# A change to a kernel

A Trainium2 kernel in raw Bass. Each change is traced through the code before it is run; then its result is given, and at the end why.

## The inputs

From the reference program:

~~~python
kernel_name = 'mk_adaln_d1_jaxref_r8_5e3a0b'
~~~

The reference program's inputs, by name, type and shape:

~~~text
L0_attn_x: float32 [4, 1024, 128]
L0_attn_W_q: float32 [128, 128]
L0_attn_W_k: float32 [128, 128]
L0_attn_W_v: float32 [128, 128]
L0_attn_W_o: float32 [128, 128]
L0_ffn_sg: float32 [352, 128]
L0_ffn_su: float32 [352, 128]
L0_ffn_sd: float32 [128, 352]
L0_ffn_rg: float32 [7, 352, 128]
L0_ffn_ru: float32 [7, 352, 128]
L0_ffn_rd: float32 [7, 128, 352]
L0_ffn_wr: float32 [7, 128]
L0_ffn_rb: float32 [7]
L0_c: float32 [4, 128]
L0_wmod: float32 [128, 768]
~~~

## The kernel

This version passes the check below. Parts that the changes do not touch are left out, as marked.

~~~python
from contextlib import ExitStack
import numpy as np
import concourse.bass as bass
from concourse import mybir
F32 = mybir.dt.float32
BF16 = mybir.dt.bfloat16
F32R = mybir.dt.float32r
ALU = mybir.AluOpType
ACT = mybir.ActivationFunctionType
AX = mybir.AxisListType
B, S, D = 4, 1024, 128
NH, DK = 16, 8
HQ = 4
NG = NH // HQ
NQ = B * NG
T = 128
TB = S // T
NT = B * TB
CH = 512
NP = 3
KR = NP * NP * DK
KM = KR + NP
VW = 32
NE, NI = 7, 352
EX = NE + 1
IC = [(0, 128), (128, 128), (256, 96)]
EPS = 1e-5
SCALE = float(DK) ** -0.5
LOW = -3.0e38
CG = CH // T
STEPS = [(c, k, max(0, k - CG * c) * T) for c in range(S // CH) for k in range(CG * (c + 1))]
NS = len(STEPS)
PIECES = []
# ... lines 34 to 41 left out
NM = len(PIECES)
EARLY = NM // HQ
SLOTS = 3
STEP_COST, PIECE_COST = 60, 120
SHIFT_SLOT = (NS - 3) * SLOTS
RING = 3
# ... lines 48 to 58 left out
    plan, at = [], 0
# ... lines 60 to 73 left out
def adaln_block(nc, x_d, wq_d, wk_d, wv_d, wo_d, sw_g_d, sw_u_d, sw_d_d, wr_d, rb_d, c_d, wmod_d,
                cos_d, sin_d, eye_d, tri_d, out_d):
    KPART = [0, 1, 2, 0, 1]
    qs_d = nc.dram_tensor("q_parts_scratch", [NQ, NP, DK * HQ, S], BF16, kind="Internal").ap()
    ks_d = nc.dram_tensor("k_parts_scratch", [NQ, len(KPART), DK * HQ, S], BF16, kind="Internal").ap()
    ctx = ExitStack()
    with ctx:
        def sb(name, shape, dt=F32, at=None):
            return (at or ctx).enter_context(nc.sbuf_tensor(name, shape, dt))
        def sem(name):
            return ctx.enter_context(nc.semaphore(name))
        xs = sb("xs", [T, NT, D])
        eye = sb("eye", [128, 128])
        wo = sb("wo", [D, D])
        gate_a = sb("gate_a", [128, B, D])
# ... lines 89 to 91 left out
        o_all = sb("o_all", [T, NQ, TB, HQ * DK])
        stats = sb("stats", [T, NT, 6])
        mean = sb("mean", [T, NT])
        part_a = sb("part_a", [T, NT])
        part_b = sb("part_b", [T, NT])
        rstd = sb("rstd", [T, NT])
        rb = sb("rb", [128, NE])
        wr = sb("wr", [D, NE])
        xn = sb("xn", [T, 2, CG, D])
# ... lines 101 to 114 left out
        pre = ExitStack()
# ... lines 116 to 123 left out
        cos = sb("cos", [128, S], at=pre)
        sin = sb("sin", [128, S], at=pre)
        rot = sb("rot", [128, 3, CH], at=pre)
        qk_parts = sb("qk_parts", [128, 2, 2, NP, CH], BF16, at=pre)
# ... lines 128 to 130 left out
        moe = ctx
        h2_hi = sb("h2_hi", [D, NT * T], F32R, at=moe)
        h2_lo = sb("h2_lo", [D, NT * T], F32R, at=moe)
        w_raw = sb("w_raw", [D, 2, 2, NI], at=moe)
        w_hi = sb("w_hi", [D, EX, 2, NI], F32R, at=moe)
        w_lo = sb("w_lo", [D, EX, 2, NI], F32R, at=moe)
        wd = sb("wd", [128, EX, len(IC), D], at=moe)
        o_tile = sb("o_tile", [T, 2, CG, D], at=moe)
# ... lines 139 to 149 left out
        ps = ctx.enter_context(nc.psum_tensor("ps", [128, 8, CH], F32))
        s_in0 = sem("s_in0")
        s_in = sem("s_in")
        s_x = sem("s_x")
        s_link = sem("s_link")
# ... lines 155 to 159 left out
        s_var = sem("s_var")
        s_std = sem("s_std")
        s_seen_act, s_seen_pool, s_seen_dve = sem("s_seen_act"), sem("s_seen_pool"), sem("s_seen_dve")
        s_xn = sem("s_xn")
        s_tp = sem("s_tp")
        s_hT = sem("s_hT")
        s_qk = sem("s_qk")
        s_qk_free = sem("s_qk_free")
        s_v = sem("s_v")
        s_v_free = sem("s_v_free")
        s_xn_free = sem("s_xn_free")
        s_hT_free = sem("s_hT_free")
        s_parts = sem("s_parts")
        s_spill = [sem(f"s_spill{m}") for m in range(2)]
        s_fill = sem("s_fill")
        s_qk_in = [sem(f"s_qk_in{m}") for m in range(3)]
        s_ring = sem("s_ring")
# ... lines 177 to 186 left out
        s_otile = sem("s_otile")
        s_ot = sem("s_ot")
        s_oT = sem("s_oT")
        s_proj = sem("s_proj")
        s_x2 = sem("s_x2")
        s_var2 = sem("s_var2")
        s_std2 = sem("s_std2")
        s_xn2 = sem("s_xn2")
# ... lines 195 to 197 left out
        s_lg_free = sem("s_lg_free")
# ... lines 199 to 201 left out
        s_wraw = [sem(f"s_wraw{m}") for m in range(2)]
        s_wsplit = sem("s_wsplit")
# ... lines 204 to 212 left out
        def quad(i, r):
            return 3 * i + r
        def third(i, r):
            return i + r // 3
        FULL = ring_plan(True, True, True)
        FIRST = ring_plan(False, True, True)
        PRE = [("max", 0, p) for p in range(NM)] + [("shift", 0, None)] + [("max", 1, p) for p in range(EARLY)]
# ... lines 220 to 222 left out
        RL = len(FULL)
        assert RL % RING == 0
        def ring_base(i, r):
            if isinstance(i, int):
                n = quad(i, r)
                if n == 0:
                    return len(PRE)
                return R1 + RL * (min(n, NQ - 2 + 0) - 1) + (len(LAST1) if n >= NQ - 1 else 0) \
                    + (len(LAST0) if n >= NQ else 0)
            return quad(i, r) * RL + (R1 - RL)
        def ring_bank(i, r, k):
            if isinstance(i, int):
                return (ring_base(i, r) + k) % RING
            return (R1 + k) % RING
        def plan_of(i, r):
            if isinstance(i, int):
                n = quad(i, r)
                return {0: FIRST, NQ - 2: LAST1, NQ - 1: LAST0}.get(n, FULL)
            return FULL
        def quads(eng, body):
            body(0, 0)
            with eng.Fori(0, 4) as i:
                for r in (1, 2, 3):
                    body(i, r)
            for r in (1, 2, 3):
                body(4, r)
        @block.sync
        def _(sp):
            for dst, src in ((c_t[:], c_d), (wmod[:], wmod_d.rearrange("k (j f) -> k j f", j=6)),
                             (eye[:], eye_d)):
                sp.dma_start(dst, src).then_inc(s_in0, 16)
            xv = x_d.rearrange("(t p) d -> p t d", p=T)
            for b in range(B):
                sp.dma_start(xs[:, b * TB:(b + 1) * TB, :], xv[:, b * TB:(b + 1) * TB, :]).then_inc(s_x, 16)
            for dst, src in ((wq[:], wq_d.rearrange("j k m -> k j m")), (wk[:], wk_d.rearrange("j k m -> k j m")),
                             (wv[:], wv_d), (cos[:], cos_d), (sin[:], sin_d), (wo[:], wo_d), (tri[:], tri_d),
                             (wr[:], wr_d), (rb[:], rb_d[0:1, :].to_broadcast((128, NE)))):
                sp.dma_start(dst, src).then_inc(s_in, 16)
            with sp.Fori(0, B) as b:
                for u in range(2):
# ... lines 263 to 267 left out
            def load_quad(i, r):
                n, m = quad(i, r), r % 3
                q = qs_d[bass.ds(n, 1), :, :, :].rearrange("n p (d h) s -> (n p d) (h s)", h=HQ)
                k = ks_d[bass.ds(n, 1), :, :, :].rearrange("n p (d h) s -> (n p d) (h s)", h=HQ)
                w = NP * DK
                for j in range(NP):
                    sp.dma_start(qa[m][j * w:(j + 1) * w, :], q[0:w, :]).then_inc(s_qk_in[m], 16)
                    sp.dma_start(ka[m][j * w:(j + 1) * w, :], k[j * DK:j * DK + w, :]).then_inc(s_qk_in[m], 16)
            def load_shift(i, r):
                m = r % 3
                sp.wait_ge(s_mparts, quad(i, r) + 1)
                for p in range(NP):
                    sp.dma_start(qa[m][KR + p:KR + p + 1, :].rearrange("o (a t) -> o a t", t=T),
                                 mparts[m][:, p, :]).then_inc(s_m_in[m], 16)
# ... lines 282 to 287 left out
            def body(i, r):
                n = quad(i, r)
                if not (isinstance(i, int) and n + 2 >= NQ):
                    if not (isinstance(i, int) and n == 0):
                        sp.wait_ge(s_scores, n * (2 * NS))
                    load_quad(i, r + 2)
                if not (isinstance(i, int) and n + 1 >= NQ):
                    load_shift(i, r + 1)
            quads(sp, body)
            sp.wait_ge(s_ring_free, ring_base(0, NQ) + 1)
            for c, (i0, w) in enumerate(IC):
                sp.dma_start(wd[0:w, :, c, :], sw_d_d[:, i0:i0 + w, :].rearrange("e p h -> p e h")).then_inc(s_wd, 16)
            for e in range(EX):
                if e >= 2:
                    sp.wait_ge(s_wsplit, 2 * (e - 1))
                sp.dma_start(w_raw[:, e % 2, 0, :], sw_g_d[e, :, :]).then_inc(s_wraw[e % 2], 16)
                sp.dma_start(w_raw[:, e % 2, 1, :], sw_u_d[e, :, :]).then_inc(s_wraw[e % 2], 16)
            ov = out_d.rearrange("(t p) d -> p t d", p=T)
            with sp.Fori(0, B) as b:
                for u in range(2):
                    sp.wait_ge(s_res, b * 2 + u + 1)
                    sp.dma_start(ov[:, bass.ds(b * TB + u * CG, CG), :],
                                 xs[:, bass.ds(b * TB + u * CG, CG), :]).then_inc(s_out, 16)
            sp.wait_ge(s_out, 16 * 2 * B)
        @block.gpsimd
        def _(pool):
            for m in range(3):
                nc.gpsimd.memset(ka[m][64:KM, :], 1.0)
                last = nc.gpsimd.memset(qa[m][64:KM, :], 0.0)
            last.then_inc(s_fill, 1)
            pool.wait_ge(s_fill, 1)
            for m in range(3):
                nc.gpsimd.memset(v4[m][:], 0.0).then_inc(s_glink, 1)
            pool.wait_ge(s_glink, 3)
            for m in range(3):
                nc.gpsimd.memset(v4[m][:, :, :, DK:DK + 1], 1.0).then_inc(s_glink, 1)
            pool.wait_ge(s_glink, 6)
            def values(i, r):
                m = r % 3
                nc.gpsimd.tensor_copy(v4[m][:, :, :, 0:DK],
                                      v_all[:, bass.ds(quad(i, r), 1), :, :].rearrange("p n k (h d) -> p (n k) h d", h=HQ)
                                      ).then_inc(s_v4, 1)
            pool.wait_ge(s_v_free, 2 * B)
            values(0, 0)
            def body(i, r):
                n = quad(i, r)
                if not (isinstance(i, int) and n + 1 >= NQ):
                    if not (isinstance(i, int) and n == 0):
                        pool.wait_ge(s_pv, n * NS - (NS - 1))
                    values(i, r + 1)
                for s, (c, k, q0) in enumerate(STEPS):
                    if k < CG * c:
                        continue
                    pool.wait_ge(s_exp, n * (2 * NS) + 2 * (s + 1))
                    pool.sem_inc(s_seen_pool, 1)
                    p = probs[s % 4][:, :, 0:T]
                    nc.gpsimd.affine_select(out=p, in_=p, compare_op=ALU.is_ge, fill=0.0, base=0,
                                            pattern=[[0, HQ], [1, T]], channel_multiplier=-1).then_inc(s_mask, 1)
            quads(pool, body)
        @block.scalar
        def _(act):
            act.wait_ge(s_in0, 48)
            nc.scalar.activation(c_s[:], c_t[:], ACT.Silu).then_inc(s_csilu, 1)
            act.wait_ge(s_var, 1)
            nc.scalar.activation(rstd[:], rstd[:], ACT.Sqrt).then_inc(s_std, 1)
            act.wait_ge(s_mod, 1)
            with act.Fori(0, B) as b:
                for u in range(2):
                    n = b * 2 + u
                    act.wait_ge(s_tp, n + 1)
                    act.wait_ge(s_hT_free, n + 1)
                    act.sem_inc(s_seen_act, 1)
                    nc.scalar.activation(hT[:, u, :], ps[:, u, :], ACT.Identity, scale=mod1[:, 0, bass.ds(b, 1)],
                                         bias=mod1[:, 1, bass.ds(b, 1)]).then_inc(s_hT, 1)
                    act.wait_ge(s_v, n + 1)
                    act.sem_inc(s_seen_act, 1)
                    nc.scalar.activation(
                        v_all[:, bass.ds(b * NG, NG), u * CG:(u + 1) * CG, :].rearrange("p g j e -> p j g e"),
                        ps[:, 6 + u, :].rearrange("p (j g e) -> p j g e", j=CG, g=NG), ACT.Copy).then_inc(s_v_free, 1)
            def copy_out(i, r, c, k):
                n = quad(i, r)
                act.wait_ge(s_pv, n * NS + CG + c * 2 * CG)
                if not (isinstance(i, int) and n == 0):
                    j, q = (i, r) if c else (i, r - 1)
                    if isinstance(i, int):
                        j, q = 0, quad(i, q)
                    at = [x[1:] for x in plan_of(j, q)].index(("norm", -1, 1) if c else ("norm", 0, 0))
                    act.wait_ge(s_ring, ring_base(j, q) + (at + 1))
                nc.scalar.activation(outT[:, c, :], ps[:, 4, :], ACT.Copy).then_inc(s_outT, 1)
# ... lines 377 to 392 left out
            with act.Fori(0, B) as b:
                for u in range(2):
                    n = b * 2 + u
                    act.wait_ge(s_ot, n + 1)
                    nc.scalar.activation(oT[:, u, :], ps[:, u, :], ACT.Copy).then_inc(s_oT, 1)
            act.wait_ge(s_var2, 1)
            nc.scalar.activation(rstd[:], rstd[:], ACT.Sqrt).then_inc(s_std2, 1)
            with act.Fori(0, B) as b:
                for u in range(2):
                    n = b * 2 + u
                    act.wait_ge(s_tp2, n + 1)
                    act.wait_ge(s_lg_free, n + 1)
                    act.sem_inc(s_seen_act, 1)
                    nc.scalar.activation(hT[:, u, :], ps[:, 4 + u, :], ACT.Identity, scale=mod2[:, 0, bass.ds(b, 1)],
                                         bias=mod2[:, 1, bass.ds(b, 1)]).then_inc(s_hT2, 1)
            act.wait_ge(s_max7, 1)
            nc.scalar.activation(prob[:], logit[:], ACT.Exp).then_inc(s_exp7, 1)
            with act.Fori(0, B) as b:
                for u in range(2):
                    for e in range(EX):
                        for c, (i0, w) in enumerate(IC):
                            g = (b * 2 + u) * (EX * len(IC)) + e * len(IC) + c
                            act.wait_ge(s_gu, g + 1)
                            act.wait_ge(s_hid, g + 1)
                            nc.scalar.activation(sg[0:w, c, :], ps[0:w, 2 * c, :], ACT.Silu).then_inc(s_silu, 1)
        @block.vector
        def _(dve):
            chain = [0]
            def link(ins):
                chain[0] += 1
                ins.then_inc(s_link, 1)
                dve.wait_ge(s_link, chain[0])
            V = nc.vector
            dve.sem_inc(s_qk_free, 2)
            dve.sem_inc(s_xn_free, 2)
            dve.sem_inc(s_hT_free, 2)
# ... lines 429 to 433 left out
            def layernorm_stats(done, std):
                def tiles(t0):
                    for j in range(TB):
                        V.bn_stats(stats[:, bass.ds(t0 + j, 1), :].rearrange("p o s -> p (o s)"),
                                   xs[:, bass.ds(t0 + j, 1), :].rearrange("p o s -> p (o s)"))
                with dve.Fori(0, B) as b:
                    tiles(b * TB)
                m0, q0, m1, q1 = stats[:, :, 1], stats[:, :, 2], stats[:, :, 4], stats[:, :, 5]
                link(V.drain())
                link(V.tensor_tensor(mean[:], m0, m1, ALU.add))
                link(V.tensor_tensor(part_a[:], m0, m1, ALU.subtract))
                link(V.tensor_tensor(part_b[:], q0, q1, ALU.add))
                link(V.tensor_scalar(mean[:], mean[:], 0.5, None, ALU.mult))
                link(V.tensor_tensor(part_a[:], part_a[:], part_a[:], ALU.mult))
                link(V.tensor_scalar(part_b[:], part_b[:], 1.0 / D, EPS, ALU.mult, ALU.add))
                V.scalar_tensor_tensor(rstd[:], part_a[:], 0.25, part_b[:], ALU.mult, ALU.add).then_inc(done, 1)
                dve.wait_ge(std, 1)
                link(V.reciprocal(rstd[:], rstd[:]))
            dve.wait_ge(s_x, 16 * B)
            layernorm_stats(s_var, s_std)
# ... lines 454 to 468 left out
            base = chain[0]
            PER = 16
            with dve.Fori(0, B) as b:
                for u in range(2):
                    n = b * 2 + u
                    step = [0]
                    def ulink(ins):
                        step[0] += 1
                        ins.then_inc(s_link, 1)
                        dve.wait_ge(s_link, n * PER + (base + step[0]))
                    dve.wait_ge(s_xn_free, n + 1)
                    for j in range(CG):
                        t = b * TB + (u * CG + j)
                        last = V.tensor_scalar(xn[:, u, j, :], xs[:, bass.ds(t, 1), :].rearrange("p o d -> p (o d)"),
                                               mean[:, bass.ds(t, 1)], rstd[:, bass.ds(t, 1)],
                                               ALU.subtract, ALU.mult)
                    last.then_inc(s_xn, 1)
                    for w in range(2):
                        dve.wait_ge(s_qk, n * 2 + w + 1)
                        if w == 0:
                            dve.wait_ge(s_spill[u], b * (16 * (NP + len(KPART))) + 16)
                        part = [qk_parts[:, u, w, p, :] for p in range(NP)]
                        pb = 2 + 2 * w
                        V.tensor_tensor(rot[:, 0, :], ps[:, pb, :], cos[:, u * CH:(u + 1) * CH], ALU.mult)
                        ulink(V.tensor_tensor(rot[:, 1, :], ps[:, pb + 1, :], sin[:, u * CH:(u + 1) * CH], ALU.mult))
                        dve.sem_inc(s_qk_free, 1)
                        ulink(V.tensor_tensor(rot[:, 0, :], rot[:, 0, :], rot[:, 1, :], ALU.add))
                        ulink(V.tensor_copy(part[0], rot[:, 0, :]))
                        ulink(V.tensor_tensor(rot[:, 1, :], rot[:, 0, :], part[0], ALU.subtract))
                        ulink(V.tensor_copy(part[1], rot[:, 1, :]))
                        V.tensor_tensor(part[2], rot[:, 1, :], part[1], ALU.subtract).then_inc(s_parts, 1)
                        ulink(V.tensor_copy(rot[:, 2, 0:8], rot[:, 1, 0:8]))
                    while step[0] < PER:
                        step[0] += 1
                        dve.sem_inc(s_link, 1)
            chain[0] = base + PER * 2 * B
            def shift_parts(m, bank):
                part = [mparts[m][:, p, :] for p in range(NP)]
                neg = ps[0:HQ * TB, bank, 0:T]
                return [lambda: V.tensor_scalar(part[0], neg, -1.0, None, ALU.mult),
                        lambda: V.scalar_tensor_tensor(mrest[:], neg, -1.0, part[0], ALU.mult, ALU.subtract),
                        lambda: V.tensor_copy(part[1], mrest[:]),
                        lambda: V.tensor_tensor(part[2], mrest[:], part[1], ALU.subtract)]
            aux = chain[0]
            AUX = 7
# ... lines 514 to 550 left out
            def full_max(m):
                V.tensor_tensor(rowmax[m][:, :, CG:TB], rowmax[m][:, :, CG:TB], leftmax[m][:], ALU.max).then_inc(s_rowmax, 1)
# ... lines 553 to 606 left out
            chain[0] = lend + 2
            def tile_pair(b, u):
                return b * TB + u * CG
            base2 = chain[0]
            def by_tile(n, b, u):
                V.tensor_copy(o_tile[:, u, :, :].rearrange("p j (g e) -> p j g e", g=NG),
                              o_all[:, bass.ds(b * NG, NG), u * CG:(u + 1) * CG, :].rearrange("p g j e -> p j g e")
                              ).then_inc(s_otile, 1)
            dve.wait_ge(s_ring_free, ring_base(0, NQ) + 1)
            with dve.Fori(0, B) as b:
                for u in range(2):
                    n = b * 2 + u
                    by_tile(n, b, u)
                    dve.wait_ge(s_proj, n + 1)
                    V.tensor_tensor(att_o[:, u, :].rearrange("p (j d) -> p j d", j=CG),
                                    ps[:, 2 + u, :].rearrange("p (j d) -> p j d", j=CG),
                                    gate_a[:, bass.ds(b, 1), :].to_broadcast((T, CG, D)), ALU.mult).then_inc(s_link, 1)
                    dve.wait_ge(s_link, n + (base2 + 1))
                    xt = xs[:, bass.ds(tile_pair(b, u), CG), :]
                    V.tensor_tensor(xt, xt, att_o[:, u, :].rearrange("p (j d) -> p j d", j=CG),
                                    ALU.add).then_inc(s_x2, 1)
            chain[0] = base2 + 2 * B
            dve.wait_ge(s_x2, 2 * B)
            layernorm_stats(s_var2, s_std2)
            base3 = chain[0]
            with dve.Fori(0, B) as b:
                for u in range(2):
                    n = b * 2 + u
                    for j in range(CG):
                        t = b * TB + (u * CG + j)
                        if j == 0:
                            dve.wait_ge(s_lg_free, n + 1)
                        last = V.tensor_scalar(xn[:, u, j, :], xs[:, bass.ds(t, 1), :].rearrange("p o d -> p (o d)"),
                                               mean[:, bass.ds(t, 1)], rstd[:, bass.ds(t, 1)],
                                               ALU.subtract, ALU.mult)
                    last.then_inc(s_xn2, 1)
                    dve.wait_ge(s_hT2, n + 1)
                    cols = bass.ds(n * CH, CH)
                    V.tensor_copy(h2_hi[:, cols], hT[:, u, :]).then_inc(s_link, 1)
                    dve.wait_ge(s_link, n + (base3 + 1))
                    V.tensor_tensor(h2_lo[:, cols], hT[:, u, :], h2_hi[:, cols].bitcast(F32), ALU.subtract).then_inc(s_split2, 1)
                    dve.wait_ge(s_lg, n + 1)
                    V.tensor_tensor(logit[:, bass.ds(tile_pair(b, u), CG), :],
                                    ps[:, 6 + u, 0:CG * NE].rearrange("p (j e) -> p j e", j=CG),
                                    rb[:].unsqueeze(1).to_broadcast((T, CG, NE)), ALU.add).then_inc(s_lg_free, 1)
            chain[0] = base3 + 2 * B
            for e in range(EX):
                dve.wait_ge(s_wraw[e % 2], 32 * (e // 2 + 1))
                V.tensor_copy(w_hi[:, e, :, :], w_raw[:, e % 2, :, :]).then_inc(s_wsplit, 1)
                dve.wait_ge(s_wsplit, 2 * e + 1)
                V.tensor_tensor(w_lo[:, e, :, :], w_raw[:, e % 2, :, :], w_hi[:, e, :, :].bitcast(F32),
                                ALU.subtract).then_inc(s_wsplit, 1)
            dve.wait_ge(s_lg_free, 2 + 2 * B)
            link(V.tensor_reduce(rsum[:], logit[:], AX.X, ALU.max))
            V.tensor_tensor(logit[:], logit[:], rsum[:].unsqueeze(2).to_broadcast((T, NT, NE)), ALU.subtract).then_inc(s_max7, 1)
            dve.wait_ge(s_exp7, 1)
            link(V.reduce_sum(rsum[:], prob[:], AX.X))
# ... lines 664 to 693 left out
            def finish(b, u):
                n = b * 2 + u
                dve.wait_ge(s_dn_free, (n + 1) * EX + 2)
                V.tensor_tensor(acc[:, u, :, :], acc[:, u, :, :], gate_b[:, bass.ds(b, 1), :].to_broadcast((T, CG, D)),
                                ALU.mult).then_inc(s_link, 1)
                dve.wait_ge(s_link, n + (base4 + 1))
                xt = xs[:, bass.ds(tile_pair(b, u), CG), :]
                V.tensor_tensor(xt, xt, acc[:, u, :, :], ALU.add).then_inc(s_res, 1)
# ... lines 702 to 714 left out
        def _(pe):
            MM = nc.tensor.matmul
# ... lines 717 to 727 left out
            with pe.Fori(0, B) as b:
                for u in range(2):
                    n = b * 2 + u
                    pe.wait_ge(s_xn, n + 1)
                    pe.wait_ge(s_hT_free, n + 1)
                    for j in range(CG):
                        last = nc.tensor.transpose(ps[:, u, j * T:(j + 1) * T], xn[:, u, j, :], eye[:])
                    last.then_inc(s_tp, 1)
                    pe.wait_ge(s_hT, n + 1)
                    pe.sem_inc(s_xn_free, 1)
                    for w, mat in enumerate((wq, wk)):
                        pe.wait_ge(s_qk_free, n * 2 + w + 1)
# ... lines 740 to 745 left out
                    pe.wait_ge(s_v_free, n + 1)
                    pe.sem_inc(s_hT_free, 1)
            def piece(m, bank, what):
                h, q, k0, w, diag = PIECES[what]
                return MM(ps[:, bank, 0:w], qa[m][0:KR, h * S + q * T:h * S + (q + 1) * T],
                          ka[m][0:KR, h * S + k0:h * S + k0 + w], start=True, stop=True)
            def ring_write(i, r, bank, kind, off, what):
                m = (r + off) % 3
                if kind == "max":
                    if what == 0:
                        pe.wait_ge(s_qk_in[m], (third(i, r + off) + 1) * (2 * NP * 16))
                    last = piece(m, bank, what)
                elif kind == "shift":
                    pe.wait_ge(s_rowmax, quad(i, r + off) + 1)
                    last = nc.tensor.transpose(ps[0:HQ * TB, bank, 0:T],
                                               rowmax[m][:].rearrange("p h q -> p (h q)"), eye[:])
                else:
                    pe.wait_ge(s_outT, 2 * quad(i, r + off) + what + 1)
                    for j in range(CG):
                        last = nc.tensor.transpose(ps[:, bank, j * T:(j + 1) * T], outT[:, what, j * T:(j + 1) * T], eye[:])
                last.then_inc(s_ring, 1)
            for k, (kind, off, what) in enumerate(PRE):
# ... lines 768 to 792 left out
                def ring_entries(slot):
                    while ks[0] < len(plan) and plan[ks[0]][0] <= slot:
                        k = ks[0]
                        _, kind, off, what = plan[k]
                        pe.wait_ge(s_ring_free, rbase + (k + 1 - RING))
                        ring_write(i, r, 5 + ring_bank(i, r, k), kind, off, what)
                        ks[0] += 1
# ... lines 800 to 818 left out
            ring_write(5, 1, 5 + endbase % RING, "norm", -1, 1)
            pe.wait_ge(s_ring_free, ring_base(0, NQ) + 1)
            with pe.Fori(0, B) as b:
                for u in range(2):
                    n = b * 2 + u
                    pe.wait_ge(s_otile, n + 1)
                    for j in range(CG):
                        last = nc.tensor.transpose(ps[:, u, j * T:(j + 1) * T], o_tile[:, u, j, :], eye[:])
                    last.then_inc(s_ot, 1)
                    pe.wait_ge(s_oT, n + 1)
# ... lines 829 to 831 left out
                    pe.wait_ge(s_x2, n + 1)
            with pe.Fori(0, B) as b:
                for u in range(2):
                    n = b * 2 + u
                    pe.wait_ge(s_xn2, n + 1)
                    for j in range(CG):
                        last = nc.tensor.transpose(ps[:, 4 + u, j * T:(j + 1) * T], xn[:, u, j, :], eye[:])
                    last.then_inc(s_tp2, 1)
                    pe.wait_ge(s_hT2, n + 1)
                    for j in range(CG):
                        last = MM(ps[:, 6 + u, j * NE:(j + 1) * NE], hT[:, u, j * T:(j + 1) * T], wr[:], start=True, stop=True)
                    last.then_inc(s_lg, 1)
            pe.wait_ge(s_lg_free, 2 + 2 * B)
            pe.wait_ge(s_split2, 2 * B)
            pe.wait_ge(s_wsplit, 2 * EX)
            pe.wait_ge(s_wd, 16 * len(IC))
            def down(b, u, e):
                d = (b * 2 + u) * EX + e
                pe.wait_ge(s_hid, (d + 2) * len(IC))
                pe.wait_ge(s_dn_free, d + 1)
                for j in range(CG):
                    for c, (i0, w) in enumerate(IC):
                        last = MM(ps[:, 6 + e % 2, j * D:(j + 1) * D], hid[0:w, e % 2, c, j * T:(j + 1) * T],
                                  wd[0:w, e, c, :], start=(c == 0), stop=(c == len(IC) - 1))
                last.then_inc(s_dn, 1)
# ... lines 857 to 872 left out
_INS = ["x", "wq", "wk", "wv", "wo", "gate", "up", "down", "wr", "rb", "c", "wmod", "cos", "sin", "eye", "tri"]
def kernel(L0_attn_x, L0_attn_W_q, L0_attn_W_k, L0_attn_W_v, L0_attn_W_o, L0_ffn_sg, L0_ffn_su, L0_ffn_sd,
# ... lines 875 to 877 left out
    def rows(w, swap):
        w = np.asarray(w).reshape(NG, HQ, DK, D)
        if swap:
            w = w[:, :, [d ^ 1 for d in range(DK)], :]
        return w.transpose(0, 2, 1, 3).reshape(D, D).T
    def both(w):
        return np.stack([rows(w, False), rows(w, True)])
# ... lines 885 to 887 left out
    cos = np.cos(ang)[:, dim // 2].T
    sin = np.sin(ang)[:, dim // 2].T * np.where(dim % 2 == 0, -1.0, 1.0)[:, None]
    tri = np.zeros((T, CH), np.float32)
    tri[:, CH - T:] = np.where(np.arange(T)[None, :] > np.arange(T)[:, None], LOW, 0.0)
    def experts(shared, routed):
        return np.concatenate([np.asarray(shared)[None], np.asarray(routed)])
# ... lines 894 to 899 left out
        cos.astype(np.float32), sin.astype(np.float32), np.eye(128, dtype=np.float32), tri,
# ... lines 901 to 903 left out
    for name, a in zip(_INS, vals):
        a = np.ascontiguousarray(a)
        arrays[f"in_{name}"] = a
        args.append(nc.dram_tensor(f"in_{name}", a.shape, mybir.dt.from_np(a.dtype), kind="ExternalInput").ap())
    out = nc.dram_tensor("out", (B * S, D), F32, kind="ExternalOutput").ap()
# ... lines 909 to 912 left out
~~~

## The check

Each version is built for the chip and then run in the instruction-level simulator with its race detector on. The run must end, and the outputs must be finite and agree with the reference within bounds. A version can fail by a data race, a semaphore race, a deadlock, NaN or inf, wrong values, a read of memory that it has not written, or a refusal by the build. The simulator fills memory that was never written with NaN and refuses most reads of bytes that still belong to an earlier tile.

## Change 1, to the kernel above

~~~diff
--- before.py
+++ after.py
@@ -89,7 +89,8 @@
         gate_b = sb("gate_b", [128, B, D])
         mod1 = sb("mod1", [D, 2, B])
         mod2 = sb("mod2", [D, 2, B])
-        o_all = sb("o_all", [T, NQ, TB, HQ * DK])
+        xn = sb("xn", [T, NT, D])
+        o_all = xn[:].rearrange("p t d -> p (t d)").rearrange("p (n k e) -> p n k e", n=NQ, k=TB)
         stats = sb("stats", [T, NT, 6])
         mean = sb("mean", [T, NT])
         part_a = sb("part_a", [T, NT])
@@ -97,7 +98,6 @@
         rstd = sb("rstd", [T, NT])
         rb = sb("rb", [128, NE])
         wr = sb("wr", [D, NE])
-        xn = sb("xn", [T, 2, CG, D])
         hT = sb("hT", [D, 2, CH])
         att = ExitStack()
         v_all = sb("v_all", [T, NQ, TB, HQ * DK], at=att)
@@ -123,7 +123,7 @@
         mag = sb("mag", [128, 2, B * D], at=pre)
         cos = sb("cos", [128, S], at=pre)
         sin = sb("sin", [128, S], at=pre)
-        rot = sb("rot", [128, 3, CH], at=pre)
+        rot = sb("rot", [128, 2, 2, 2, CH], at=pre)
         qk_parts = sb("qk_parts", [128, 2, 2, NP, CH], BF16, at=pre)
         pre.close()
         probs = [sb(f"probs{m}", [T, HQ, CH], at=att) for m in range(4)]
@@ -135,7 +135,7 @@
         w_hi = sb("w_hi", [D, EX, 2, NI], F32R, at=moe)
         w_lo = sb("w_lo", [D, EX, 2, NI], F32R, at=moe)
         wd = sb("wd", [128, EX, len(IC), D], at=moe)
-        o_tile = sb("o_tile", [T, 2, CG, D], at=moe)
+        o_tile = sb("o_tile", [T, NT, D], at=moe)
         oT = sb("oT", [D, 2, CH], at=moe)
         att_o = sb("att_o", [T, 2, CH], at=moe)
         logit = sb("logit", [T, NT, NE], at=moe)
@@ -150,7 +150,7 @@
         ps = ctx.enter_context(nc.psum_tensor("ps", [128, 8, CH], F32))
         s_in0 = sem("s_in0")
         s_in = sem("s_in")
-        s_x = sem("s_x")
+        s_x = [sem(f"s_x_row{b}") for b in range(B)]
         s_link = sem("s_link")
         s_glink = sem("s_glink")
         s_csilu = sem("s_csilu")
@@ -164,11 +164,13 @@
         s_tp = sem("s_tp")
         s_hT = sem("s_hT")
         s_qk = sem("s_qk")
-        s_qk_free = sem("s_qk_free")
+        s_prod = sem("s_prod")
+        s_sum = sem("s_sum")
+        s_hi = sem("s_hi")
+        s_rest = sem("s_rest")
+        s_mid = sem("s_mid")
         s_v = sem("s_v")
         s_v_free = sem("s_v_free")
-        s_xn_free = sem("s_xn_free")
-        s_hT_free = sem("s_hT_free")
         s_parts = sem("s_parts")
         s_spill = [sem(f"s_spill{m}") for m in range(2)]
         s_fill = sem("s_fill")
@@ -188,6 +190,7 @@
         s_ot = sem("s_ot")
         s_oT = sem("s_oT")
         s_proj = sem("s_proj")
+        s_gated = sem("s_gated")
         s_x2 = sem("s_x2")
         s_var2 = sem("s_var2")
         s_std2 = sem("s_std2")
@@ -200,7 +203,8 @@
         s_max7 = sem("s_max7")
         s_exp7 = sem("s_exp7")
         s_wraw = [sem(f"s_wraw{m}") for m in range(2)]
-        s_wsplit = sem("s_wsplit")
+        s_whi = sem("s_whi")
+        s_wlo = sem("s_wlo")
         s_wd = sem("s_wd")
         s_gu = sem("s_gu")
         s_silu = sem("s_silu")
@@ -253,7 +257,7 @@
                 sp.dma_start(dst, src).then_inc(s_in0, 16)
             xv = x_d.rearrange("(t p) d -> p t d", p=T)
             for b in range(B):
-                sp.dma_start(xs[:, b * TB:(b + 1) * TB, :], xv[:, b * TB:(b + 1) * TB, :]).then_inc(s_x, 16)
+                sp.dma_start(xs[:, b * TB:(b + 1) * TB, :], xv[:, b * TB:(b + 1) * TB, :]).then_inc(s_x[b], 16)
             for dst, src in ((wq[:], wq_d.rearrange("j k m -> k j m")), (wk[:], wk_d.rearrange("j k m -> k j m")),
                              (wv[:], wv_d), (cos[:], cos_d), (sin[:], sin_d), (wo[:], wo_d), (tri[:], tri_d),
                              (wr[:], wr_d), (rb[:], rb_d[0:1, :].to_broadcast((128, NE)))):
@@ -299,7 +303,7 @@
                 sp.dma_start(wd[0:w, :, c, :], sw_d_d[:, i0:i0 + w, :].rearrange("e p h -> p e h")).then_inc(s_wd, 16)
             for e in range(EX):
                 if e >= 2:
-                    sp.wait_ge(s_wsplit, 2 * (e - 1))
+                    sp.wait_ge(s_wlo, e - 1)
                 sp.dma_start(w_raw[:, e % 2, 0, :], sw_g_d[e, :, :]).then_inc(s_wraw[e % 2], 16)
                 sp.dma_start(w_raw[:, e % 2, 1, :], sw_u_d[e, :, :]).then_inc(s_wraw[e % 2], 16)
             ov = out_d.rearrange("(t p) d -> p t d", p=T)
@@ -344,6 +348,10 @@
                     nc.gpsimd.affine_select(out=p, in_=p, compare_op=ALU.is_ge, fill=0.0, base=0,
                                             pattern=[[0, HQ], [1, T]], channel_multiplier=-1).then_inc(s_mask, 1)
             quads(pool, body)
+            for e in range(EX):
+                pool.wait_ge(s_whi, e + 1)
+                nc.gpsimd.tensor_tensor(w_lo[:, e, :, :], w_raw[:, e % 2, :, :], w_hi[:, e, :, :].bitcast(F32),
+                                        ALU.subtract).then_inc(s_wlo, 1)
         @block.scalar
         def _(act):
             act.wait_ge(s_in0, 48)
@@ -355,10 +363,17 @@
                 for u in range(2):
                     n = b * 2 + u
                     act.wait_ge(s_tp, n + 1)
-                    act.wait_ge(s_hT_free, n + 1)
                     act.sem_inc(s_seen_act, 1)
                     nc.scalar.activation(hT[:, u, :], ps[:, u, :], ACT.Identity, scale=mod1[:, 0, bass.ds(b, 1)],
                                          bias=mod1[:, 1, bass.ds(b, 1)]).then_inc(s_hT, 1)
+                for u in range(2):
+                    n = b * 2 + u
+                    for w in range(2):
+                        act.wait_ge(s_sum, n * 2 + w + 1)
+                        nc.scalar.activation(qk_parts[:, u, w, 0, :], rot[:, u, w, 0, :], ACT.Copy).then_inc(s_hi, 1)
+                    for w in range(2):
+                        act.wait_ge(s_rest, n * 2 + w + 1)
+                        nc.scalar.activation(qk_parts[:, u, w, 1, :], rot[:, u, w, 1, :], ACT.Copy).then_inc(s_mid, 1)
                     act.wait_ge(s_v, n + 1)
                     act.sem_inc(s_seen_act, 1)
                     nc.scalar.activation(
@@ -394,7 +409,13 @@
                 for u in range(2):
                     n = b * 2 + u
                     act.wait_ge(s_ot, n + 1)
+                    act.wait_ge(s_gated, n + 1)
                     nc.scalar.activation(oT[:, u, :], ps[:, u, :], ACT.Copy).then_inc(s_oT, 1)
+            def first_part(e):
+                act.wait_ge(s_wraw[e % 2], 32 * (e // 2 + 1))
+                nc.scalar.activation(w_hi[:, e, :, :], w_raw[:, e % 2, :, :], ACT.Copy).then_inc(s_whi, 1)
+            for e in range(EX // 2):
+                first_part(e)
             act.wait_ge(s_var2, 1)
             nc.scalar.activation(rstd[:], rstd[:], ACT.Sqrt).then_inc(s_std2, 1)
             with act.Fori(0, B) as b:
@@ -405,6 +426,8 @@
                     act.sem_inc(s_seen_act, 1)
                     nc.scalar.activation(hT[:, u, :], ps[:, 4 + u, :], ACT.Identity, scale=mod2[:, 0, bass.ds(b, 1)],
                                          bias=mod2[:, 1, bass.ds(b, 1)]).then_inc(s_hT2, 1)
+            for e in range(EX // 2, EX):
+                first_part(e)
             act.wait_ge(s_max7, 1)
             nc.scalar.activation(prob[:], logit[:], ACT.Exp).then_inc(s_exp7, 1)
             with act.Fori(0, B) as b:
@@ -423,21 +446,20 @@
                 ins.then_inc(s_link, 1)
                 dve.wait_ge(s_link, chain[0])
             V = nc.vector
-            dve.sem_inc(s_qk_free, 2)
-            dve.sem_inc(s_xn_free, 2)
-            dve.sem_inc(s_hT_free, 2)
+            dve.sem_inc(s_prod, 2)
+            dve.sem_inc(s_hT, 2)
+            dve.sem_inc(s_oT, 2)
+            dve.sem_inc(s_gated, 2)
             dve.sem_inc(s_lg_free, 2)
             dve.sem_inc(s_hid, len(IC))
             dve.sem_inc(s_dn_free, 2)
             for u in range(2):
                 dve.sem_inc(s_spill[u], 16)
-            def layernorm_stats(done, std):
-                def tiles(t0):
-                    for j in range(TB):
-                        V.bn_stats(stats[:, bass.ds(t0 + j, 1), :].rearrange("p o s -> p (o s)"),
-                                   xs[:, bass.ds(t0 + j, 1), :].rearrange("p o s -> p (o s)"))
-                with dve.Fori(0, B) as b:
-                    tiles(b * TB)
+            def tile_stats(t0, count):
+                for j in range(count):
+                    V.bn_stats(stats[:, bass.ds(t0 + j, 1), :].rearrange("p o s -> p (o s)"),
+                               xs[:, bass.ds(t0 + j, 1), :].rearrange("p o s -> p (o s)"))
+            def layernorm_scale(done, std):
                 m0, q0, m1, q1 = stats[:, :, 1], stats[:, :, 2], stats[:, :, 4], stats[:, :, 5]
                 link(V.drain())
                 link(V.tensor_tensor(mean[:], m0, m1, ALU.add))
@@ -449,8 +471,21 @@
                 V.scalar_tensor_tensor(rstd[:], part_a[:], 0.25, part_b[:], ALU.mult, ALU.add).then_inc(done, 1)
                 dve.wait_ge(std, 1)
                 link(V.reciprocal(rstd[:], rstd[:]))
-            dve.wait_ge(s_x, 16 * B)
-            layernorm_stats(s_var, s_std)
+            for b in range(B):
+                dve.wait_ge(s_x[b], 16)
+                tile_stats(b * TB, TB)
+            layernorm_scale(s_var, s_std)
+            def normalise(done):
+                with dve.Fori(0, B) as b:
+                    for j in range(TB):
+                        t = b * TB + j
+                        last = V.tensor_scalar(xn[:, bass.ds(t, 1), :].rearrange("p o d -> p (o d)"),
+                                               xs[:, bass.ds(t, 1), :].rearrange("p o d -> p (o d)"),
+                                               mean[:, bass.ds(t, 1)], rstd[:, bass.ds(t, 1)],
+                                               ALU.subtract, ALU.mult)
+                        if j % CG == CG - 1:
+                            last.then_inc(done, 1)
+            normalise(s_xn)
             link(V.tensor_copy(c_b[:], c_s[:].unsqueeze(2).to_broadcast((D, B, 128))))
             dve.sem_inc(s_cb, 1)
             dve.wait_ge(s_modps, 1)
@@ -466,42 +501,35 @@
                                             ALU.add, ALU.mult))
             dve.sem_inc(s_mod, 1)
             dve.wait_ge(s_in, 16 * 9)
-            base = chain[0]
-            PER = 16
             with dve.Fori(0, B) as b:
                 for u in range(2):
                     n = b * 2 + u
-                    step = [0]
-                    def ulink(ins):
-                        step[0] += 1
-                        ins.then_inc(s_link, 1)
-                        dve.wait_ge(s_link, n * PER + (base + step[0]))
-                    dve.wait_ge(s_xn_free, n + 1)
-                    for j in range(CG):
-                        t = b * TB + (u * CG + j)
-                        last = V.tensor_scalar(xn[:, u, j, :], xs[:, bass.ds(t, 1), :].rearrange("p o d -> p (o d)"),
-                                               mean[:, bass.ds(t, 1)], rstd[:, bass.ds(t, 1)],
-                                               ALU.subtract, ALU.mult)
-                    last.then_inc(s_xn, 1)
-                    for w in range(2):
+                    dve.wait_ge(s_spill[u], b * (16 * (NP + len(KPART))) + 16)
+                    part = [[qk_parts[:, u, w, p, :] for p in range(NP)] for w in range(2)]
+                    ra = [rot[:, u, w, 0, :] for w in range(2)]
+                    rb_ = [rot[:, u, w, 1, :] for w in range(2)]
+                    def products(w):
                         dve.wait_ge(s_qk, n * 2 + w + 1)
-                        if w == 0:
-                            dve.wait_ge(s_spill[u], b * (16 * (NP + len(KPART))) + 16)
-                        part = [qk_parts[:, u, w, p, :] for p in range(NP)]
-                        pb = 2 + 2 * w
-                        V.tensor_tensor(rot[:, 0, :], ps[:, pb, :], cos[:, u * CH:(u + 1) * CH], ALU.mult)
-                        ulink(V.tensor_tensor(rot[:, 1, :], ps[:, pb + 1, :], sin[:, u * CH:(u + 1) * CH], ALU.mult))
-                        dve.sem_inc(s_qk_free, 1)
-                        ulink(V.tensor_tensor(rot[:, 0, :], rot[:, 0, :], rot[:, 1, :], ALU.add))
-                        ulink(V.tensor_copy(part[0], rot[:, 0, :]))
-                        ulink(V.tensor_tensor(rot[:, 1, :], rot[:, 0, :], part[0], ALU.subtract))
-                        ulink(V.tensor_copy(part[1], rot[:, 1, :]))
-                        V.tensor_tensor(part[2], rot[:, 1, :], part[1], ALU.subtract).then_inc(s_parts, 1)
-                        ulink(V.tensor_copy(rot[:, 2, 0:8], rot[:, 1, 0:8]))
-                    while step[0] < PER:
-                        step[0] += 1
-                        dve.sem_inc(s_link, 1)
-            chain[0] = base + PER * 2 * B
+                        V.tensor_tensor(ra[w], ps[:, 2 + 2 * w, :], cos[:, u * CH:(u + 1) * CH], ALU.mult)
+                        V.tensor_tensor(rb_[w], ps[:, 3 + 2 * w, :], sin[:, u * CH:(u + 1) * CH],
+                                        ALU.mult).then_inc(s_prod, 1)
+                    def rotated(w):
+                        dve.wait_ge(s_prod, n * 2 + w + 3)
+                        V.tensor_tensor(ra[w], ra[w], rb_[w], ALU.add).then_inc(s_sum, 1)
+                    def rest(w):
+                        dve.wait_ge(s_hi, n * 2 + w + 1)
+                        V.tensor_tensor(rb_[w], ra[w], part[w][0], ALU.subtract).then_inc(s_rest, 1)
+                    def last_part(w):
+                        dve.wait_ge(s_mid, n * 2 + w + 1)
+                        V.tensor_tensor(part[w][2], rb_[w], part[w][1], ALU.subtract).then_inc(s_parts, 1)
+                    products(0)
+                    products(1)
+                    rotated(0)
+                    rotated(1)
+                    rest(0)
+                    rest(1)
+                    last_part(0)
+                    last_part(1)
             def shift_parts(m, bank):
                 part = [mparts[m][:, p, :] for p in range(NP)]
                 neg = ps[0:HQ * TB, bank, 0:T]
@@ -607,39 +635,31 @@
             chain[0] = lend + 2
             def tile_pair(b, u):
                 return b * TB + u * CG
-            base2 = chain[0]
-            def by_tile(n, b, u):
-                V.tensor_copy(o_tile[:, u, :, :].rearrange("p j (g e) -> p j g e", g=NG),
-                              o_all[:, bass.ds(b * NG, NG), u * CG:(u + 1) * CG, :].rearrange("p g j e -> p j g e")
-                              ).then_inc(s_otile, 1)
             dve.wait_ge(s_ring_free, ring_base(0, NQ) + 1)
             with dve.Fori(0, B) as b:
                 for u in range(2):
-                    n = b * 2 + u
-                    by_tile(n, b, u)
+                    V.tensor_copy(o_tile[:, bass.ds(tile_pair(b, u), CG), :].rearrange("p j (g e) -> p j g e", g=NG),
+                                  o_all[:, bass.ds(b * NG, NG), u * CG:(u + 1) * CG, :].rearrange("p g j e -> p j g e")
+                                  ).then_inc(s_otile, 1)
+            with dve.Fori(0, B) as b:
+                for u in range(2):
+                    n = b * 2 + u
                     dve.wait_ge(s_proj, n + 1)
                     V.tensor_tensor(att_o[:, u, :].rearrange("p (j d) -> p j d", j=CG),
                                     ps[:, 2 + u, :].rearrange("p (j d) -> p j d", j=CG),
-                                    gate_a[:, bass.ds(b, 1), :].to_broadcast((T, CG, D)), ALU.mult).then_inc(s_link, 1)
-                    dve.wait_ge(s_link, n + (base2 + 1))
+                                    gate_a[:, bass.ds(b, 1), :].to_broadcast((T, CG, D)), ALU.mult).then_inc(s_gated, 1)
+                    dve.wait_ge(s_gated, n + 3)
                     xt = xs[:, bass.ds(tile_pair(b, u), CG), :]
                     V.tensor_tensor(xt, xt, att_o[:, u, :].rearrange("p (j d) -> p j d", j=CG),
                                     ALU.add).then_inc(s_x2, 1)
-            chain[0] = base2 + 2 * B
-            dve.wait_ge(s_x2, 2 * B)
-            layernorm_stats(s_var2, s_std2)
+                    dve.wait_ge(s_x2, n + 1)
+                    tile_stats(tile_pair(b, u), CG)
+            layernorm_scale(s_var2, s_std2)
+            normalise(s_xn2)
             base3 = chain[0]
             with dve.Fori(0, B) as b:
                 for u in range(2):
                     n = b * 2 + u
-                    for j in range(CG):
-                        t = b * TB + (u * CG + j)
-                        if j == 0:
-                            dve.wait_ge(s_lg_free, n + 1)
-                        last = V.tensor_scalar(xn[:, u, j, :], xs[:, bass.ds(t, 1), :].rearrange("p o d -> p (o d)"),
-                                               mean[:, bass.ds(t, 1)], rstd[:, bass.ds(t, 1)],
-                                               ALU.subtract, ALU.mult)
-                    last.then_inc(s_xn2, 1)
                     dve.wait_ge(s_hT2, n + 1)
                     cols = bass.ds(n * CH, CH)
                     V.tensor_copy(h2_hi[:, cols], hT[:, u, :]).then_inc(s_link, 1)
@@ -650,12 +670,6 @@
                                     ps[:, 6 + u, 0:CG * NE].rearrange("p (j e) -> p j e", j=CG),
                                     rb[:].unsqueeze(1).to_broadcast((T, CG, NE)), ALU.add).then_inc(s_lg_free, 1)
             chain[0] = base3 + 2 * B
-            for e in range(EX):
-                dve.wait_ge(s_wraw[e % 2], 32 * (e // 2 + 1))
-                V.tensor_copy(w_hi[:, e, :, :], w_raw[:, e % 2, :, :]).then_inc(s_wsplit, 1)
-                dve.wait_ge(s_wsplit, 2 * e + 1)
-                V.tensor_tensor(w_lo[:, e, :, :], w_raw[:, e % 2, :, :], w_hi[:, e, :, :].bitcast(F32),
-                                ALU.subtract).then_inc(s_wsplit, 1)
             dve.wait_ge(s_lg_free, 2 + 2 * B)
             link(V.tensor_reduce(rsum[:], logit[:], AX.X, ALU.max))
             V.tensor_tensor(logit[:], logit[:], rsum[:].unsqueeze(2).to_broadcast((T, NT, NE)), ALU.subtract).then_inc(s_max7, 1)
@@ -725,26 +739,26 @@
             last.then_inc(s_modps, 1)
             pe.wait_ge(s_mod, 1)
             pe.wait_ge(s_in, 16 * 9)
-            with pe.Fori(0, B) as b:
+            for b in range(B):
                 for u in range(2):
                     n = b * 2 + u
                     pe.wait_ge(s_xn, n + 1)
-                    pe.wait_ge(s_hT_free, n + 1)
+                    pe.wait_ge(s_hT, n + 1)
                     for j in range(CG):
-                        last = nc.tensor.transpose(ps[:, u, j * T:(j + 1) * T], xn[:, u, j, :], eye[:])
+                        last = nc.tensor.transpose(ps[:, u, j * T:(j + 1) * T],
+                                                   xn[:, b * TB + u * CG + j, :], eye[:])
                     last.then_inc(s_tp, 1)
-                    pe.wait_ge(s_hT, n + 1)
-                    pe.sem_inc(s_xn_free, 1)
+                for u in range(2):
+                    n = b * 2 + u
+                    pe.wait_ge(s_hT, n + 3)
                     for w, mat in enumerate((wq, wk)):
-                        pe.wait_ge(s_qk_free, n * 2 + w + 1)
+                        pe.wait_ge(s_prod, n * 2 + w + 1)
                         for j in range(2):
                             last = MM(ps[:, 2 + 2 * w + j, :], mat[:, j, :], hT[:, u, :], start=True, stop=True)
                         last.then_inc(s_qk, 1)
                     for j in range(CG):
                         last = MM(ps[:, 6 + u, j * D:(j + 1) * D], hT[:, u, j * T:(j + 1) * T], wv[:], start=True, stop=True)
                     last.then_inc(s_v, 1)
-                    pe.wait_ge(s_v_free, n + 1)
-                    pe.sem_inc(s_hT_free, 1)
             def piece(m, bank, what):
                 h, q, k0, w, diag = PIECES[what]
                 return MM(ps[:, bank, 0:w], qa[m][0:KR, h * S + q * T:h * S + (q + 1) * T],
@@ -764,6 +778,7 @@
                     for j in range(CG):
                         last = nc.tensor.transpose(ps[:, bank, j * T:(j + 1) * T], outT[:, what, j * T:(j + 1) * T], eye[:])
                 last.then_inc(s_ring, 1)
+            pe.wait_ge(s_v_free, 2 * B)
             for k, (kind, off, what) in enumerate(PRE):
                 if k >= RING:
                     pe.wait_ge(s_ring_free, k - RING + 1)
@@ -818,32 +833,40 @@
             pe.wait_ge(s_ring_free, endbase + 1 - RING)
             ring_write(5, 1, 5 + endbase % RING, "norm", -1, 1)
             pe.wait_ge(s_ring_free, ring_base(0, NQ) + 1)
-            with pe.Fori(0, B) as b:
+            for b in range(B):
                 for u in range(2):
                     n = b * 2 + u
                     pe.wait_ge(s_otile, n + 1)
+                    pe.wait_ge(s_oT, n + 1)
                     for j in range(CG):
-                        last = nc.tensor.transpose(ps[:, u, j * T:(j + 1) * T], o_tile[:, u, j, :], eye[:])
+                        last = nc.tensor.transpose(ps[:, u, j * T:(j + 1) * T],
+                                                   o_tile[:, b * TB + u * CG + j, :], eye[:])
                     last.then_inc(s_ot, 1)
-                    pe.wait_ge(s_oT, n + 1)
+                for u in range(2):
+                    n = b * 2 + u
+                    pe.wait_ge(s_oT, n + 3)
+                    pe.wait_ge(s_gated, n + 1)
                     for j in range(CG):
                         last = MM(ps[:, 2 + u, j * D:(j + 1) * D], oT[:, u, j * T:(j + 1) * T], wo[:], start=True, stop=True)
                     last.then_inc(s_proj, 1)
-                    pe.wait_ge(s_x2, n + 1)
-            with pe.Fori(0, B) as b:
+            for b in range(B):
                 for u in range(2):
                     n = b * 2 + u
                     pe.wait_ge(s_xn2, n + 1)
+                    pe.wait_ge(s_lg_free, n + 1)
                     for j in range(CG):
-                        last = nc.tensor.transpose(ps[:, 4 + u, j * T:(j + 1) * T], xn[:, u, j, :], eye[:])
+                        last = nc.tensor.transpose(ps[:, 4 + u, j * T:(j + 1) * T],
+                                                   xn[:, b * TB + u * CG + j, :], eye[:])
                     last.then_inc(s_tp2, 1)
+                for u in range(2):
+                    n = b * 2 + u
                     pe.wait_ge(s_hT2, n + 1)
                     for j in range(CG):
                         last = MM(ps[:, 6 + u, j * NE:(j + 1) * NE], hT[:, u, j * T:(j + 1) * T], wr[:], start=True, stop=True)
                     last.then_inc(s_lg, 1)
             pe.wait_ge(s_lg_free, 2 + 2 * B)
             pe.wait_ge(s_split2, 2 * B)
-            pe.wait_ge(s_wsplit, 2 * EX)
+            pe.wait_ge(s_wlo, EX)
             pe.wait_ge(s_wd, 16 * len(IC))
             def down(b, u, e):
                 d = (b * 2 + u) * EX + e
~~~

### Trace

1. Hunks in order.
 - `o_all` becomes a view of `xn`, now `[T, NT, D]`.
 - `rot` becomes `[128,2,2,2,CH]`; `o_tile` becomes `[T,NT,D]`.
 - `s_x` becomes four semaphores. `s_prod`, `s_sum`, `s_hi`, `s_rest`, `s_mid`, `s_gated`, `s_whi`, `s_wlo` are new; `s_qk_free`, `s_xn_free`, `s_hT_free`, `s_wsplit` go.
 - SP gates `w_raw` refills on `s_wlo`; Pool computes `w_lo`.
 - ScalarE makes both bf16 parts of q/k and all of `w_hi`.
 - VectorE seeds `s_prod`, `s_hT`, `s_oT`, `s_gated`, splits stats from scale, and normalises up front.
 - PE unrolls three loops and does both transposes of a row before its matmuls.

2. Shapes and space. NG = 4, NQ = 16, so `o_all` holds 16·8·32 = 4096 floats, the same as `xn` 32·128. The merge and split of free dims is contiguous. `xn`/`o_all` together shrink by 4 KiB, `rot` grows from 6 to 16 KiB in `pre`, `o_tile` from 4 to 16 KiB. Several allocations are left out, so no total can be formed.

3. Does the alias lose data? First `normalise` fills `xn`, and PE transposes read it. The row-3 transposes precede the last `s_qk` on PE, where matmuls complete in program order; VectorE waits for that `s_qk` before any attention output. Later, `o_all` is copied to `o_tile` with `s_otile`; PE waits `s_otile` n+1 before `s_proj`, and VectorE waits `s_proj` up to 8 before the second `normalise`. `dve.wait_ge(s_proj, n + 1)` at n = 7 orders the overwrite.

4. Banks 0/1 and `hT`, first phase. `s_hT` starts at 2. PE n=0 needs 1, n=1 needs 2, n=2 needs 3 (ScalarE has read bank 0 for n=0), n=7 needs 8. Matmul n needs n+3: 3 for n=0, 10 for n=7. Only VectorE's seed can satisfy the first wait, and ScalarE adds only after `s_tp`, which follows that wait, so the two incrementers are ordered. Is `hT[:,0]` overwritten early? ScalarE n=2 waits `s_tp` 3, whose transpose follows the matmuls of n=0 and n=1 on PE.

5. Banks 6/7 lost the per-trip wait `pe.wait_ge(s_v_free, n + 1)`. Can PE write bank 6 at n=2 while ScalarE still reads n=0? PE first needs `s_hT` ≥ 5, the third ScalarE `hT` write. In ScalarE's program that comes after both `v_all` copies of row 0, and the Trainium skill's PSUM page calls the ScalarE queue strict FIFO. So the copy precedes it. The ring's use of 6/7 is covered by the added `pe.wait_ge(s_v_free, 2 * B)`.

6. Banks 2-5. `s_prod` starts at 2. PE n=0 needs 1, 2; n=1 needs 3, 4, which are the products of n=0; n=7 needs 15, 16. The increment rides on the second product, after the first on VectorE's in-order queue. Ring bank 5 after the loop: the first `max` waits `s_qk_in`, fed by SP after its spill loop, itself behind `s_parts` (the exact waits are left out and unchanged; `s_parts` still counts 2 per n).

7. q/k chain. At n=0: products raise `s_prod` to 3, 4; `rotated` waits 3 and then 4; ScalarE waits `s_sum` 1, 2 and gives `s_hi` 1, 2; `rest` waits them and gives `s_rest`; ScalarE gives `s_mid`; `last_part` gives `s_parts`. At n=7 `rotated` waits 17, 18, and 2 + 16 = 18 exists. No cycle: ScalarE takes `hi` 0, 1, then `mid` 0, 1, matching VectorE's order; its next wait `s_v` needs PE, which needs products and the `hT` writes that ScalarE issues earlier in the row. PE at n=1 needs products of n=0, already made.

8. Are ScalarE's part writes safe against the spill DMA? VectorE waits `s_spill[u]` (16 at b=0, 144 at b=1) before products, and ScalarE writes only after `s_sum`. `rot` halves are rewritten at n+2; `last_part` waited `s_mid`, hence both ScalarE reads are over. Buffers reusing `pre` come in attention, behind the spills.

9. Stats. `s_x[b]` reaches 16 for one DMA each, a full count. `tile_stats` in the projection loop waits `s_x2` n+1 first. `link(V.drain())` still follows. `s_link` use: the `ulink` block and `base` adjustment go together; the gating increment moves to `s_gated` and `chain[0] = base2 + 2 * B` goes too. Counts stay consistent.

10. Projection. `s_oT` and `s_gated` start at 2. Transpose n=2 needs `s_oT` 3, the read of bank 0 for n=0; matmul n needs n+3. Bank 2 at n=2 needs `s_gated` 3, the read for n=0. ScalarE rewriting `oT[:,0]` at n=2 also needs `s_gated` 3, which implies the n=0 projection ended. `att_o[:,0]` is rewritten after `dve.wait_ge(s_x2, n + 1)`. PE, ScalarE and VectorE stay on separate banks. `o_tile` has eight disjoint pieces, written after the final `s_ring_free` wait, so att memory is idle.

11. Second normalise and router. PE n waits `s_lg_free` n+1 with a seed of 2: n=2 needs 3, the n=0 logits, which follow ScalarE's read of bank 4 and PE's read of `hT`. Row 0 transposes need 1 and 2, so no deadlock. Bank 6 reuse at n=2 lies behind the same wait.

12. Weights. `w_raw` e=2 needs `s_wlo` 1; Pool gave that after `s_whi` 1, so both readers of slot 0 are finished. e=7 needs 6. Could ScalarE's `first_part(2)` before `s_var2` block things? It needs Pool's e=0, and Pool needs `s_whi` 1, from the earlier `first_part(0)`, and `quads` finished, which the SP refill fence already follows. PE waits `s_wlo` 8, implying every `s_whi`. Both halves are fp32-sized SBUF data, so Pool touches no PSUM. Rounding in `w_hi` on another engine is compensated, because `w_lo` subtracts the stored value. The Trainium skill does not say whether Pool may write float32r; the operation is an ordinary two-input subtract in SBUF.

13. Weighing. No race, cycle or unwritten read was found. The riskiest new access is PE's rewrite of banks 6/7 without its own `s_v_free` wait, closed by `pe.wait_ge(s_hT, n + 3)` with ScalarE's order. What remains is the unseen space total and the float32r output on Pool. The forecast is a pass.

Verdict before the run: it passes the check (chance of passing: 80 in 100).

### Result

The version passed the check.

## Why change 1 passed

A near version failed with a data race:

~~~text
PsumBankConflict: PSUM bank conflict (core 0): PE WRITE(ps) and the earlier Activation READ(ps) both use PSUM bank 7, partitions 0-31, and nothing orders them: the earlier instruction is Activation instruction #50 and engine PE is only synchronized with Activation instructions through #49.
Prior Instruction I-789 : ACT Activation out=[dt.float32@v_all_set:R[Activation_tmp_787][[4096, 128], [32, 4], [256, 4], [1, 32]]] in=[dt.float32@ps_set+3584:[[4096, 128], [1, 512]], 0, 1, 0] func=ActivationFunctionType.Copy  update:S[s_v_free]++1
[cut]
~~~

From that version to this one:

~~~diff
--- before.py
+++ after.py
@@ -779,4 +779,5 @@
                         last = nc.tensor.transpose(ps[:, bank, j * T:(j + 1) * T], outT[:, what, j * T:(j + 1) * T], eye[:])
                 last.then_inc(s_ring, 1)
+            pe.wait_ge(s_v_free, 2 * B)
             for k, (kind, off, what) in enumerate(PRE):
                 if k >= RING:
~~~

The easiest place to break was the handover from the first phase to the score ring. PE lost `pe.wait_ge(s_v_free, n + 1)`. Inside the loop a rewrite of bank `6 + u` two trips later waits on `pe.wait_ge(s_hT, n + 3)`, which comes from a ScalarE instruction issued after that bank's `v_all` copy. The last row, n = 6 and 7, has no later `hT` write, so no wait in PE's loop covers those two copies. Ring writes go to banks `5 + ...`, so 6 and 7 are reused at once.

The near version differs only by the missing `pe.wait_ge(s_v_free, 2 * B)`. Its message names a PE write and the earlier Activation #50, a Copy from `ps_set+3584` into `v_all`; 3584 / 512 = 7, so bank 7. From the printed ScalarE code, 2 + 4 × 12 = 50, which makes #50 the n = 7 copy. PE was ordered only through #49, the last `s_mid` copy, likely by way of `s_parts`, the spill and `s_qk_in`. That takes in the n = 6 copy, #45, so of the two only the n = 7 copy was left unordered. The PE writer is likely an early `PRE` piece.

In the kernel before the change the removed per-trip wait reached 8 at n = 7, the count that `2 * B` asks for. The rule, that two engines on one bank and one 32-partition quadrant must be ordered, comes from the message and the Trainium skill's PSUM page.

The trace in hindsight. The forecast was right, and step 5 decided it: it separated the in-loop reuse from the ring's and gave the latter `pe.wait_ge(s_v_free, 2 * B)`, the very line the near version lacks.

No step that carries the forecast proves false. Step 1 says ScalarE makes "both bf16 parts", but `NP` is 3: ScalarE makes parts 0 and 1, and VectorE's `last_part` still makes part 2. Step 10's "separate banks" holds only between ScalarE and VectorE: PE writes banks 0 to 3, which those two read, and the waits it lists order them. Recounted: `s_hT` 3 and 10, `s_prod` 17 and 18, spill 16 and 144, `s_wlo` 1 and 6, sizes 6 to 16 KiB and 4 to 16 KiB.

Step 13 ranks the in-loop rewrite as riskiest, while the run shows the exposed pair is after the loop, closed by the line step 5 quoted.

Steps 2, 6 and 8 lean on left-out allocations and spill waits; step 12 left float32r on Pool open. The pass settles space, and that the build takes that output; the chip is not run.

To carry over. When a per-trip wait guarding a PSUM bank is removed because a later trip's semaphore implies it, check the last trips separately: they have no later trip, so the next phase to use those banks needs its own wait unless an order it already has covers them.
